# A change to a kernel

A Trainium2 kernel in raw Bass. Each change is traced through the code before it is run; then its result is given, and at the end why.

## The inputs

The reference program's inputs, by name, type and shape:

~~~text
x: float32 [16, 256, 128]
ctx_768: float32 [16, 64, 96]
mask_1x1xSxS2_bk0: bool [1, 1, 256, 64]
g_xattn: float32 [4]
g_ffn: float32 [4]
L0_xattn_Wq: float32 [128, 512]
L0_xattn_Wk: float32 [96, 512]
L0_xattn_Wv: float32 [96, 512]
L0_xattn_Wo: float32 [512, 128]
L0_xattn_bo: float32 [128]
L0_ffn_gate_w: float32 [8, 128]
L0_ffn_down_w: float32 [8, 64, 128]
L0_ffn_down_b: float32 [8, 64]
L0_ffn_up_w: float32 [8, 128, 64]
L0_ffn_up_b: float32 [8, 128]
L1_xattn_wq: float32 [128, 128]
L1_xattn_bq: float32 [128]
L1_xattn_wk: float32 [96, 128]
L1_xattn_bk: float32 [128]
L1_xattn_wv: float32 [96, 128]
L1_xattn_bv: float32 [128]
L1_xattn_wo: float32 [128, 128]
L1_xattn_bo: float32 [128]
L1_ffn_router_w: float32 [128, 8]
L1_ffn_router_b: float32 [8]
L1_ffn_we_gate: float32 [8, 128, 128]
L1_ffn_we_up: float32 [8, 128, 128]
L1_ffn_we_down: float32 [8, 128, 128]
L2_xattn_Wq: float32 [128, 1024]
L2_xattn_Wk: float32 [96, 1024]
L2_xattn_Wv: float32 [96, 1024]
L2_xattn_Wo: float32 [1024, 128]
L2_xattn_bo: float32 [128]
L2_ffn_gate_w: float32 [8, 128]
L2_ffn_gate_bias: float32 [8]
L2_ffn_w1: float32 [8, 128, 128]
L2_ffn_w3: float32 [8, 128, 128]
L2_ffn_w2: float32 [8, 128, 128]
L2_ffn_sw1: float32 [256, 128]
L2_ffn_sw3: float32 [256, 128]
L2_ffn_sw2: float32 [128, 256]
L3_xattn_ln_gamma: float32 [128]
L3_xattn_ln_beta: float32 [128]
L3_xattn_Wq: float32 [128, 1024]
L3_xattn_Wkv: float32 [96, 2048]
L3_xattn_Wo: float32 [1024, 128]
L3_xattn_bo: float32 [128]
L3_ffn_clip_x: float32 [1]
L3_ffn_clip_down: float32 [1]
L3_ffn_w_gate: float32 [352, 128]
L3_ffn_w_up: float32 [352, 128]
L3_ffn_w_down: float32 [128, 352]
~~~

## The kernel

This version passes the check below. Parts that the changes do not touch are left out, as marked.

~~~python
from collections import namedtuple
from contextlib import ExitStack
import concourse.bass as bass
from concourse import mybir
F32 = mybir.dt.float32
BF16 = mybir.dt.bfloat16
F32R = mybir.dt.float32r
U8 = mybir.dt.uint8
I32 = mybir.dt.int32
ALU = mybir.AluOpType
ACT = mybir.ActivationFunctionType
AX = mybir.AxisListType
ds = bass.ds
P = 128
BATCHES = 16
SEQ = 256
# ... lines 17 to 19 left out
TILES = BATCHES * SEQ // P
BANK = 512
GROUPS = TILES // 4
# ... lines 23 to 30 left out
class Layer:
    def __init__(self, l, H, dh, K, before):
# ... lines 33 to 35 left out
        self.tile0 = TILES * l
        self.half0 = TILES * sum(b.halves for b in before)
# ... lines 38 to 42 left out
ATTN = []
for _l, (_heads, _dh, _rows) in enumerate([(8, 64, DC), (16, 8, DC + 1), (16, 64, DC), (16, 64, DC)]):
    ATTN.append(Layer(_l, _heads, _dh, _rows, ATTN[:]))
FIRST, LAST = -5, 36
NORM_STEPS = TILES + 5
DRAIN = range(TILES - 2, TILES + 3)
# ... lines 49 to 54 stand in the diff
SLOT = 2 * P
CAP = SPARSE * P + SLOT
SLOTS = 2 * SPARSE * P // SLOT + EXPERTS - 1
# ... lines 58 to 67 left out
SORTED = EXPERTS * CAP + (EXPERTS - 1) * SLOT
# ... lines 69 to 80 left out
DENSE = {l: dense_steps(l) for l in (1, 2)}
def part(l, last):
    return [d for d in DENSE[l] if (d.g == GROUPS - 1 and (l == 2 or d.e >= 4)) == last]
# ... lines 84 to 87 left out
def tile(l, n):
    return n if l < 2 else (n + SPARSE * (l - 1)) % TILES
# ... lines 90 to 93 left out
class Signals:
    def __init__(self, sem):
# ... lines 96 to 144 left out
        self.turned_evac = sem("turned_evac")
# ... lines 146 to 173 left out
        self.router_evac = sem("router_evac")
# ... lines 175 to 200 left out
        self.route_step = sem("route_step")
        self.x_split = sem("x_split")
        self.w_split = sem("w_split")
        self.gu_done = sem("gu_done")
# ... lines 205 to 207 left out
        self.acc_done = sem("acc_done")
# ... lines 209 to 233 left out
def opening(step):
    for t in OPENING:
        step(t, t % 4, t // 4)
def beside(step, t, between):
    step(t, t % 4, t // 4, between)
def steps(eng, step):
    for t in range(OPENING[-1] + 1, 4):
        step(t, t % 4, t // 4)
    with eng.Fori(1, 6) as i:
        for r in range(4):
# ... lines 244 to 252 stand in the diff
    k, u = (t - 12) // RG, (t - 12) % RG
    return k if u == RANK_PHASE[l] and 0 <= k < 3 else None
# ... lines 255 to 267 left out
def flamingo_program(nc, io):
    with ExitStack() as ctx:
# ... lines 270 to 275 left out
        S = [ps("S0", [P, 1024]), ps("S1", [P, 1024])]
        PT = ps("PT", [P, 1024])
        GV = ps("GV", [P, BANK])
        OX = ps("OX", [P, BANK])
        halves = lambda t: (t[:, 0:BANK], t[:, BANK:2 * BANK])
        m_banks = [halves(PT), halves(S[0])]
        n_banks = [(GV[:, :], OX[:, :]), halves(S[1])]
        x = sb("x", [P, TILES, D])
        xnT_wide = sb("xnT", [P, SPARSE + TILES * P])
# ... lines 285 to 300 left out
        ident_bf = sb("ident_bf", [P, P], BF16)
        ones = sb("ones", [P, P])
# ... lines 303 to 355 left out
        lg = sb("lg", [P, TILES, 8])
        ra = sb("ra", [P, TILES, 8])
        rb = sb("rb", [P, TILES, 8])
        oh1 = sb("oh1", [P, TILES, 8])
        oh2 = sb("oh2", [P, TILES, 8])
        m1 = sb("m1", [P, TILES])
        m2 = sb("m2", [P, TILES])
        r1 = sb("r1", [P, TILES])
        r2 = sb("r2", [P, TILES])
        xn2T = ra[:, :, :].rearrange("p t e -> p (t e)").rearrange("p (n t) -> p n t", n=2)
        gate = sb("gate", [P, RG, 8])
        tri = sb("tri", [P, P], BF16)
        ones_bf = sb("ones_bf", [P, P], BF16)
        base_row = sb("base_row", [1, RG, 8])
        slot_row = sb("slot_row", [8, 32])
        picked_bf = sb("picked_bf", [P, RG, 8], BF16)
        seen = sb("seen", [P, 4, 8], BF16)
        w_second = sb("w_second", [P, 3, RG])
        slots_of = sb("slots_of", [8, 3, 32])
        slots_bf = sb("slots_bf", [8, 32], BF16)
        slot_f = sb("slot_f", [1, 4, 32])
# ... lines 377 to 397 left out
        ys = arena[:, 7168:8192].rearrange("p (n q d) -> p n q d", n=Y_RING, q=2)
        x_sorted = nc.dram_tensor("x_sorted", (SORTED, ROW), F32, kind="Internal").ap()
# ... lines 400 to 405 stand in the diff
        q_max = sb("q_max", [P, 8])
        q_inv = sb("q_inv", [P, 8])
# ... lines 408 to 431 left out
        k0 = {1: 0, 2: len(DENSE[1])}
# ... lines 433 to 440 left out
        def _(sp):
# ... lines 442 to 466 left out
            attention_weights(ATTN[0])
# ... lines 468 to 494 left out
            attention_weights(ATTN[1])
# ... lines 496 to 502 left out
            attention_weights(ATTN[2])
# ... lines 504 to 542 left out
        def _(pool):
            pool.memset(ident[:, :], 0.0).then_inc(s.consts_made, 1)
            pool.memset(ones[:, :], 1.0).then_inc(s.consts_made, 1)
# ... lines 546 to 559 left out
            pool.tensor_copy(ident_bf[:, :], ident[:, :]).then_inc(s.consts2, 1)
# ... lines 561 to 564 left out
            def rank_constants():
                pool.memset(ones_bf[:, :], 1.0).then_inc(s.rank_consts, 1)
                pool.memset(row_d[:, :], 1.0).then_inc(s.rank_consts, 1)
                pool.memset(seen[:, :, :], 0.0).then_inc(s.rank_consts, 1)
                pool.iota(base_row[:, :, :], pattern=[[0, RG], [CAP, 8]], base=0, channel_multiplier=0,
                          allow_small_or_imprecise_dtypes=True).then_inc(s.rank_consts, 1)
                pool.iota(slot_row[:, :], pattern=[[1, 32]], base=0, channel_multiplier=0,
# ... lines 572 to 576 left out
                pool.tensor_copy(tri[:, :], row_d[:, :]).then_inc(s.rank_consts, 1)
            def scatter(l, k, v, which=(0, 1)):
                a = ATTN[l]
                if v == 0 and 0 in which:
                    if l == 1 and k == 0:
                        pool.wait_ge(s.filled, 2 * FILLS * 16)
                    done(pool, s.slot_y, SLOTS * (l - 1) - 1)
                    pool.wait_ge(s.xn2_done, a.tile0 + RG * k + RG)
                    pool.wait_ge(s.route_step, PICK0[l] + PICK_OPS[l] * k + TAILED[l])
                    pool.wait_ge(s.pos_step, POS_OPS * (3 * (l - 1) + k + 1))
                if v == 4 and 0 in which:
                    pool.wait_ge(s.scattered1, 16 * (SPARSE * (l - 1) + RG * k + RG))
                    pool.tensor_copy(token_rows[l][:, RG * k:RG * k + RG, D:ROW], w_second[:, k, :].unsqueeze(2)).then_inc(s.second_tail, 1)
                    pool.wait_ge(s.second_tail, 3 * (l - 1) + k + 1)
                pick, sm = v // 4, (s.scattered1, s.scattered2)[v // 4]
                for n in (RG * k + 2 * (v % 4) + w for w in which):
                    pool.indirect_dma_start(x_sorted, bass.IndirectOffsetOnAxis(ap=pos[l][:, pick, n:n + 1], axis=0),
                                            token_rows[l][:, n, :], None).then_inc(sm, 16)
# ... lines 595 to 604 left out
            def attention(a):
                def deviations(t, r):
                    first, second = is_tile(t + 4), is_tile(t - 1)
                    if first:
# ... lines 609 to 611 left out
                    if not first and not second:
                        return
                    kinds = slice(0 if first else 1, 2 if second else 1)
# ... lines 615 to 618 left out
                    else:
                        if first:
# ... lines 621 to 623 left out
                        pool.wait_ge(s.rstd_step, NORM_STEPS * 3 + min(t + 5, TILES) + max(t, 0))
                    pool.tensor_tensor(inverse[:, r, kinds, 1], inverse[:, r, kinds, 0], neg_half[:, :].to_broadcast(wide), ALU.pow).then_inc(s.rstd_done, 1)
                def step(t, r, i, between=None):
# ... lines 627 to 638 left out
                    if a.l in (1, 2) and t >= SCATTER_FROM[a.l]:
                        scatter(a.l, (t - SCATTER_FROM[a.l]) // 8, (t - SCATTER_FROM[a.l]) % 8, (0,))
# ... lines 641 to 656 left out
                    if chunks and 0 <= t + 2 < chunks:
# ... lines 658 to 660 left out
                        if a.l == 2:
                            pool.wait_ge(s.gu_done, k0[2])
# ... lines 663 to 668 left out
                            gather_second(a.l - 1, t + 2)
                    if a.l == 1 and t in (32, 35):
# ... lines 671 to 679 stand in the diff
            def split(high, low, src, sm, n):
                pool.tensor_copy(high, src).then_inc(sm, 1)
                pool.wait_ge(sm, n + 1)
                pool.tensor_tensor(low, src, high.bitcast(F32), ALU.subtract).then_inc(sm, 1)
            def split_tokens(l, g):
                par = g % 2
                pool.wait_ge(s.xT2_evac, TILES * l + 4 * g + 4)
                split(xh[:, par, :], xl[:, par, :], xnT[:, g * BANK:g * BANK + BANK], s.x_split, splits_before(l, g) - 2)
# ... lines 688 to 710 left out
            step = attention(ATTN[0])
            opening(step)
            steps(pool, step)
            pool.wait_ge(s.g_done, ATTN[1].gfill0)
            pool.wait_ge(s.attn_w_loaded, W_LOADS[1])
            pool.tensor_copy(wq1, wq_in[:, 0:P]).then_inc(s.wq1_copied, 1)
            pool.wait_ge(s.out_done, TILES)
# ... lines 718 to 728 left out
            pool.wait_ge(s.m_evac, ATTN[2].mn0)
            step = attention(ATTN[1])
            opening(step)
            straight(step)
            for v in range(8):
                pool.wait_ge(s.gu_done, v + 1)
                scatter(1, 2, v)
            slots(1)
            step = attention(ATTN[2])
# ... lines 738 to 748 stand in the diff
            step = attention(ATTN[3])
            opening(step)
            straight(step)
# ... lines 752 to 767 left out
        def _(act):
# ... lines 769 to 776 left out
            def prep(a, between=None):
                K = a.K
                if between:
                    between()
# ... lines 781 to 812 left out
            def attention(a):
                routed, rt0 = a.l in (1, 2), TILES * (a.l - 1)
                def step(t, r, i, between=None):
# ... lines 816 to 828 left out
                    if is_tile(n):
# ... lines 830 to 834 left out
                        if a.l == 3:
                            act.activation(dst, OX[:, 0:P], ACT.Identity, scale=ln_g[:, :], bias=ln_b[:, :]).then_inc(s.xT_evac, 1)
                        else:
                            act.activation(dst, OX[:, 0:P], ACT.Copy).then_inc(s.xT_evac, 1)
                    n = t - 3
                    if is_tile(n):
                        done(act, s.xT2_done, a.tile0 + n)
                        dst = xn2T[:, (r + 1) % 2, :] if a.l == 1 and n < SPARSE else xnT[:, ds(n * P, P)]
                        act.activation(dst, OX[:, P:2 * P], ACT.Copy, accum_out=token_sum[:, ds(n, 1)] if a.l == 0 else None).then_inc(s.xT2_evac, 1)
                    if routed and is_tile(t - 4):
                        done(act, s.router_done, rt0 + t - 4)
                        act.activation(lg[:, ds(t - 4, 1), :].rearrange("p a e -> p (a e)"), OX[:, 3 * P:3 * P + 8],
                                       ACT.Copy).then_inc(s.router_evac, 1)
                    if routed and ranked(a.l, t) is not None:
# ... lines 849 to 851 left out
                        act.activation(rk.rearrange("p t e -> p (t e)"), OX[:, 3 * P + 8:3 * P + 72], ACT.Copy).then_inc(s.rank_evac, 1)
# ... lines 853 to 885 left out
                    if is_tile(n):
                        for k in range(a.halves):
                            done(act, s.turned, a.half0 + a.halves * n + k)
                            if not a.small:
                                done(act, s.out_done, a.tile0 + n - 2)
                            act.activation(pT[:, r % 2, BANK * k:BANK * k + BANK], PT[:, BANK * k:BANK * k + BANK],
                                           ACT.Copy).then_inc(s.turned_evac, 1)
# ... lines 893 to 896 left out
                    if between:
                        between()
# ... lines 899 to 906 left out
            prep(ATTN[0], gates)
            step = attention(ATTN[0])
# ... lines 909 to 915 left out
            act.activation(w0T[:, :, :].rearrange("p a b -> p (a b)"), PT[0:8, 0:3 * BATCHES], ACT.Copy).then_inc(s.f0_T_evac, 1)
            act.wait_ge(s.f0_cols, 1)
            act.activation(w0col[:, :, :].rearrange("p a b -> p (a b)"), PT[:, BANK:BANK + 2 * BATCHES], ACT.Copy).then_inc(s.f0_cols_evac, 1)
            act.activation(table[:, :], eps[:, :], ACT.Gelu).then_inc(s.table_warm, 1)
            step1 = attention(ATTN[1])
# ... lines 921 to 931 left out
            def fold_evac(a, n):
# ... lines 933 to 936 left out
                for e in range(2):
# ... lines 938 to 944 stand in the diff
                    act.activation(silu[:, d.k % 2, :], S[0][:, BANK * (d.k % 2):BANK * (d.k % 2) + BANK], ACT.Silu).then_inc(s.silu_done, 1)
                def high(j):
                    J = SLOTS * (l - 1) + j
# ... lines 948 to 955 stand in the diff
                high(0)
                high(1)
                for j in range(SLOTS):
                    J = SLOTS * (l - 1) + j
                    act.wait_ge(s.slot_gu, J + 1)
                    done(act, s.slot_hid, J - 2)
                    act.activation(slot_silu[:, j % 2, :], slot_bank(j)[:, 0:SLOT], ACT.Silu).then_inc(s.slot_silu, 1)
                    if j + 2 < SLOTS:
                        high(j + 2)
                last = part(l, True)
                one(last[0])
                for n, d in enumerate(last):
                    def next_one():
                        if n + 1 < len(last):
                            one(last[n + 1])
                    if d.e in OPENING_EXPERT[l]:
                        beside(step, OPENING_EXPERT[l][d.e], next_one)
                    else:
                        next_one()
# ... lines 975 to 983 stand in the diff
                act.activation(wq3[:, q, :, :].rearrange("p c n -> p (c n)"), S[q % 2][:, 0:384], ACT.Copy).then_inc(s.q_evac, 1)
# ... lines 985 to 997 left out
            def silu_of(g, c):
                done(act, s.gu3_done, 3 * g + c)
                done(act, s.h3_done, 3 * (g - 1) + c)
                src = S[0][:, BANK * c:BANK * c + BANK] if c < 2 else PT[:, 0:BANK]
# ... lines 1002 to 1034 left out
        def _(dve):
# ... lines 1036 to 1048 left out
            def attention(a):
# ... lines 1050 to 1056 left out
                def step(t, r, i, between=None):
# ... lines 1058 to 1081 left out
                    if is_tile(t - 1):
# ... lines 1083 to 1087 left out
                        elif a.l == 3:
                            dve.scalar_tensor_tensor(out=xt, in0=OX[:, 2 * P:3 * P], scalar=mask_row[:, (r + 1) % 2:(r + 1) % 2 + 1], in1=xt,
                                                     op0=ALU.add, op1=ALU.add).then_inc(s.x_done, 1)
                        else:
                            dve.tensor_tensor(xt, OX[:, 2 * P:3 * P], xt, ALU.add).then_inc(s.x_done, 1)
# ... lines 1093 to 1174 left out
            def after():
                dve.wait_ge(s.route_step, route_count[0])
# ... lines 1177 to 1254 left out
            def routing1(k, at):
                L = lg[:, RG * k:RG * k + RG, :]
                if at == (0, 0):
                    dve.wait_ge(s.router_evac, RG * k + RG)
# ... lines 1259 to 1313 left out
            def routing2(k, at):
                L = lg[:, RG * k:RG * k + RG, :]
                if at == (0, 0):
                    done(dve, s.route_exp, 4 + k - 1)
                    dve.wait_ge(s.router_evac, TILES + RG * k + RG)
# ... lines 1319 to 1406 left out
            prep(ATTN[0])
            step = attention(ATTN[0])
# ... lines 1409 to 1411 left out
            dve.tensor_scalar(bq_scaled[:, :], bq_in[:, :], ATTN[1].scale, None, ALU.mult).then_inc(s.bq_made, 1)
# ... lines 1413 to 1420 left out
            dve.wait_ge(s.xT2_evac, TILES)
# ... lines 1422 to 1425 left out
            one, two, rv = oh1[0:16, 0, :], oh2[0:16, 0, :], rev[0:16, :]
            first, second, total, e2 = (v[0:16, 0:1] for v in (m1, m2, r1, r2))
            W12, T12 = lg[0:16, 3, 0:2], lg[0:16, 3, 2:4]
            route(dve.tensor_reduce(first, OX[0:16, 0:8], AX.X, ALU.max))
            route(dve.tensor_scalar(E0, OX[0:16, 0:8], first, 1.0 / SEQ, ALU.subtract, ALU.mult))
# ... lines 1431 to 1433 left out
            route(dve.tensor_scalar(one, A0, T12[:, 0:1], None, ALU.is_equal))
            route(dve.scalar_tensor_tensor(out=B0, in0=one, scalar=-BIG, in1=E0, op0=ALU.mult, op1=ALU.add))
# ... lines 1436 to 1444 left out
            route(dve.reciprocal(first, total))
            route(dve.tensor_scalar(W12[:, 0:1], first, tg[0:16, 4:5], None, ALU.mult))
            route(dve.tensor_tensor(W12[:, 1:2], W12[:, 0:1], e2, ALU.mult))
            route(dve.tensor_scalar(Z0, one, W12[:, 0:1], None, ALU.mult))
# ... lines 1449 to 1466 left out
            def add0(b):
                done(dve, s.down0_done, b)
                xb = x[:, 2 * b:2 * b + 2, :].rearrange("p t d -> p (t d)")
                dve.tensor_tensor(xb, PT[:, BANK * (b % 2):BANK * (b % 2) + SEQ], xb, ALU.add).then_inc(s.x0_done, 1)
            for b in range(3):
                up_weights(b)
            step1 = attention(ATTN[1])
# ... lines 1474 to 1484 left out
            straight(step1)
            q = link(dve, s.q_step, [0])
            def weight_scales(e):
# ... lines 1488 to 1500 left out
                if e == 6:
                    q(dve.tensor_scalar(sig[:, :], sig[:, :], 1.0, None, ALU.add))
# ... lines 1503 to 1520 stand in the diff
                slots_count(dve.tensor_scalar(slot_start[:, :], slot_f[:, 3, :], float(SLOT), None, ALU.mult))
                slots_count(dve.tensor_scalar(slot_expert[:, :], slot_f[:, 0, :], float(EXPERTS - 1), None, ALU.min))
                slots_stage[0] += 3
            slots_stage = [0]
            def last_routing1(product):
                L = lg[:, 24:32, :]
                dve.wait_ge(s.router_evac, TILES)
                dve.wait_ge(s.route_exp, 3)
                add_router_bias(L)
# ... lines 1530 to 1536 stand in the diff
                mark(dve.tensor_tensor(pick_a, one8, b8(w8[:, 0, :]), ALU.mult))
                after()
                mark(dve.tensor_tensor(pick_b, two8, b8(w8[:, 1, :]), ALU.mult))
                after()
                mark(dve.tensor_tensor(gate[:, :, :], pick_a, pick_b, ALU.add))
            def last_routing2():
# ... lines 1543 to 1545 left out
                dve.wait_ge(s.router_evac, 2 * TILES)
                dve.wait_ge(s.route_exp, 7)
                after()
                mark(dve.tensor_reduce(max8, L, AX.X, ALU.max))
                after()
                mark(dve.tensor_tensor(less8, L, b8(max8), ALU.subtract))
            def last_gates2(stage):
                if stage == 0:
                    dve.wait_ge(s.route_exp, 8)
                    after()
                    mark(dve.tensor_reduce(s1, exp8, AX.X, ALU.add))
                    after()
                    mark(dve.reciprocal(r8, s1))
                    after()
                    mark(dve.tensor_tensor(key_sc, exp8, b8(r8), ALU.mult))
                    after()
                    mark(dve.tensor_tensor(key8, key_sc, gbias[:, :].unsqueeze(1).to_broadcast([P, RG, 8]), ALU.add))
                elif stage == 1:
                    for i in range(4):
                        top_two(i, key8)
                elif stage == 2:
                    for i in range(4, 8):
                        top_two(i, key8)
                elif stage == 3:
                    for i in range(8, 11):
                        top_two(i, key8)
                elif stage == 4:
                    after()
                    mark(dve.tensor_tensor(pick_b, one8, two8, ALU.add))
                    after()
# ... lines 1576 to 1582 stand in the diff
                    b = d.k % 2
                    dve.tensor_tensor(hid[:, b, :], S[1][:, BANK * b:BANK * b + BANK], silu[:, b, :], ALU.mult).then_inc(s.hid_done, 1)
                def gather(d):
                    if not d.closes:
                        return
                    done(dve, s.down_done, d.k)
                    done(dve, s.acc_done, d.a - 1)
                    for q in range(4):
                        n = 4 * d.g + q
                        scalar = tg[:, 6:7] if d.e == 9 else gate[:, n - SPARSE, d.e:d.e + 1]
                        xt = x[:, tile(l, n), :]
                        ins = dve.scalar_tensor_tensor(out=xt, in0=PT[:, BANK * d.half + P * q:BANK * d.half + P * q + P],
                                                       scalar=scalar, in1=xt, op0=ALU.mult, op1=ALU.add)
                    ins.then_inc(s.acc_done, 1)
# ... lines 1597 to 1600 left out
                def slot_product(j):
# ... lines 1602 to 1604 left out
                    dve.tensor_tensor(slot_hid[:, j % 2, :], slot_bank(j)[:, SLOT:2 * SLOT], slot_silu[:, j % 2, :], ALU.mult).then_inc(s.slot_hid, 1)
                def slot_gated(j):
                    J = SLOTS * (l - 1) + j
                    dve.wait_ge(s.slot_down, J + 1)
                    if J >= Y_RING:
                        dve.wait_ge(s.y_stored[J % Y_RING], 16 * (J // Y_RING))
# ... lines 1611 to 1631 stand in the diff
                low(0)
                low(1)
# ... lines 1634 to 1642 left out
                last = part(l, True)
                product(last[0])
                for n, d in enumerate(last):
                    def product_gather():
                        if n + 1 < len(last):
                            product(last[n + 1])
                        gather(d)
                    if d.e in OPENING_EXPERT[l]:
                        beside(step, OPENING_EXPERT[l][d.e], product_gather)
                    else:
                        product_gather()
# ... lines 1654 to 1662 stand in the diff
            dve.wait_ge(s.amax_x_done, TILES)
            dve.tensor_reduce(amax1[:, 0:1], amax_x[:, :], AX.X, ALU.max).then_inc(s.amax_done, 1)
# ... lines 1665 to 1673 left out
            def product(g, c):
                done(dve, s.silu3_done, 3 * g + c)
                src = S[1][:, BANK * c:BANK * c + BANK] if c < 2 else PT[:, BANK:2 * BANK]
                dve.scalar_tensor_tensor(out=hid3[:, c, ds(g * BANK, BANK)], in0=src, scalar=gscale[:, 3 + c:4 + c],
                                         in1=silu3[:, c, :], op0=ALU.mult, op1=ALU.mult).then_inc(s.h3_done, 1)
# ... lines 1679 to 1683 left out
            for c in range(3):
                product(0, c)
            with dve.Fori(1, GROUPS) as g:
                product(g, 0)
                maximum(g - 1)
                product(g, 1)
                product(g, 2)
# ... lines 1691 to 1707 left out
            def scale_y(g):
# ... lines 1709 to 1711 left out
                dve.tensor_tensor(y[:, r, :, :], PT[:, BANK * r:BANK * r + BANK].rearrange("p (t d) -> p t d", d=D),
# ... lines 1713 to 1722 left out
        def _(pe):
            def mm(out, lhsT, rhs, start=True, stop=True):
                return pe.matmul(out, lhsT, rhs, start=start, stop=stop)
            def keep_busy(count, bank):
                for _ in range(count):
                    mm(bank[:, 0:P], ones[:, :], ones[:, :])
            pe.wait_ge(s.consts_made, 2)
            keep_busy(WARM_UP, OX)
# ... lines 1731 to 1736 left out
            keep_busy(WARM_WEIGHTS, OX)
# ... lines 1738 to 1757 left out
            def fold(a, n):
                q, K = n // 2, a.K
                if n == 0:
                    pe.wait_ge(s.attn_w_loaded, W_LOADS[a.l])
                    pe.wait_ge(s.router_evac, TILES * (a.l - 1))
# ... lines 1763 to 1773 left out
            def rank(l, k):
# ... lines 1775 to 1782 left out
                mm(out, ones[0:1, :], base_row[:, :, :], start=False).then_inc(s.rank_done, 1)
# ... lines 1784 to 1788 left out
            def attention(a):
                H, K = a.H, a.K
                routed, rt0 = a.l in (1, 2), TILES * (a.l - 1)
                def step(t, r, i, between=None):
# ... lines 1793 to 1824 left out
                    elif is_tile(t + 3) or is_tile(t - 3) or (routed and is_tile(t - 4)):
                        if isinstance(t, int):
                            done(pe, s.x_done, a.tile0 + min(t - 1, TILES - 1))
                            if not is_tile(t - 1):
                                done(pe, s.xT_evac, a.tile0 + min(t + 2, TILES - 1))
                                done(pe, s.xT2_evac, a.tile0 + max(min(t - 4, TILES - 1), -1))
                                if routed:
                                    done(pe, s.router_evac, rt0 + max(t - 5, -1))
# ... lines 1833 to 1836 left out
                    if routed and is_tile(t - 4):
# ... lines 1838 to 1841 left out
                        mm(OX[:, 3 * P:3 * P + 8], left, router_w[:, :] if a.l == 1 else gwT[:, 1, :]).then_inc(s.router_done, 1)
                    if routed and ranked(a.l, t) is not None:
                        rank(a.l, ranked(a.l, t))
                    if is_tile(t + 3):
                        pe.wait_ge(s.xn_done, a.tile0 + t + 4)
                        pe.transpose(OX[:, 0:P], xn[:, (r + 3) % 2, :], ident[:, :]).then_inc(s.xT_done, 1)
                    if is_tile(t - 3):
                        pe.wait_ge(s.xn2_done, a.tile0 + t - 2)
                        src = token_rows[a.l][:, t - 3, 0:D] if routed and t - 3 < SPARSE else xn2[:, (r + 1) % 2, :]
                        pe.transpose(OX[:, P:2 * P], src, ident[:, :]).then_inc(s.xT2_done, 1)
                    def output1():
                        out = GV[:, 0:P]
                        pe.wait_ge(s.attn_evac, t)
                        mm(out, ones[0:1, :], bo_in[0:1, 1, :], stop=False)
# ... lines 1856 to 1864 left out
                    def heads1():
                        pe.wait_ge(s.v_evac, a.fill0 + 2 * (2 * i + r // 2) + 2)
                        done(pe, s.x_done, a.tile0 + t - 1)
                        for c in range(8):
                            if c % 4 == 0:
                                done(pe, s.turned_evac, a.half0 + 2 * t + c // 4)
# ... lines 1871 to 1912 left out
                    def turn(k):
                        pe.wait_ge(s.probs_done, a.tile0 + t + 1)
                        done(pe, s.turned_evac, a.half0 + a.halves * (t - 1) + k)
                        for c in range(4):
                            o = BANK * k + P * c
                            ins = pe.transpose(PT[:, o:o + P], probs[:, r, o:o + P], ident[:, :])
                        ins.then_inc(s.turned, 1)
                    def output():
# ... lines 1921 to 1926 left out
                        if routed and is_tile(t - 4):
                            pe.wait_ge(s.router_evac, rt0 + t - 3)
                        if routed and ranked(a.l, t) is not None:
                            pe.wait_ge(s.rank_evac, 3 * (a.l - 1) + ranked(a.l, t) + 1)
                        for c in range(a.C):
                            if c % 4 == 0:
                                done(pe, s.turned_evac, a.half0 + a.halves * t + c // 4)
                            ins = mm(OX[:, 2 * P:3 * P], pT[:, r % 2, P * c:P * c + P], V[:, (r // 2) % 2, P * c:P * c + P],
                                     start=(c == 0), stop=(c == a.C - 1))
                        ins.then_inc(s.out_done, 1)
                    if isinstance(t, int) and t in DRAIN:
# ... lines 1938 to 1944 stand in the diff
                    if is_tile(t) and a.halves == 2:
# ... lines 1946 to 1954 left out
                    if between:
                        between()
# ... lines 1957 to 1965 left out
            prep(ATTN[0])
            pe.wait_ge(s.add_row_made, 2)
            step = attention(ATTN[0])
# ... lines 1969 to 1971 left out
            pe.wait_ge(s.xT2_evac, TILES)
            pe.wait_ge(s.f0_loaded, F0)
            pe.wait_ge(s.small_loaded, SMALL)
            pe.wait_ge(s.n_evac, ATTN[2].mn0)
            keep_busy(WARM_POOLED, S[1])
            pe.wait_ge(s.route_step, ROUTE["pooled"])
            mm(OX[0:16, 0:8], pooled[:, :], gwT[:, 0, :]).then_inc(s.f0_logits, 1)
# ... lines 1979 to 1984 left out
            for n, v in enumerate((oh1[0:16, 0, :], oh2[0:16, 0, :], lg[0:16, 2, :])):
                ins = pe.transpose(PT[0:8, 16 * n:16 * n + 16], v, ident[0:16, 0:16])
            ins.then_inc(s.f0_gates_T, 1)
            pe.wait_ge(s.f0_T_evac, 1)
            for k in range(2):
                rows = slice(BN * k, BN * k + BN)
                mm(PT[rows, BANK:BANK + 16], ones[0:16, 0:BN], ra[0:16, 2 * k:2 * k + 2, :].rearrange("p a e -> p (a e)"))
                ins = mm(PT[rows, BANK + 16:BANK + 32], db_in[:, :], w0T[:, k, :])
            ins.then_inc(s.f0_cols, 1)
            pe.wait_ge(s.f0_idx, 1)
            pe.wait_ge(s.m_evac, ATTN[2].mn0)
# ... lines 1996 to 2001 left out
            def down0(b):
# ... lines 2003 to 2006 left out
                mm(PT[:, o:o + SEQ].rearrange("p (q d) -> p q d", q=2), w0T[:, 2, b:b + 1].to_broadcast([8, P]),
                   upb_in[:, :].unsqueeze(1).to_broadcast([8, 2, D]), stop=False)
                for q in range(2):
                    ins = mm(PT[:, o + P * q:o + P * q + P], h0[:, b % 4, P * q:P * q + P], wu_sel[:, b, :], start=False, stop=q == 1)
                ins.then_inc(s.down0_done, 1)
            pe.wait_ge(s.wq1_copied, 1)
            step1 = attention(ATTN[1])
            for b in range(3):
                up0(b)
            for b in range(BATCHES):
# ... lines 2017 to 2022 left out
                else:
# ... lines 2024 to 2044 stand in the diff
                    pe.wait_ge(s.x_split, splits_before(l, d.g))
                    high, low = xh[:, par, :], xl[:, par, :]
                    for n, sm in enumerate((s.silu_done, s.hid_done)):
                        done(pe, sm, d.k - 2)
                        cols = slice(P * (E * n + d.e), P * (E * n + d.e) + P)
                        o = S[n][:, BANK * b:BANK * b + BANK]
                        mm(o, w_low[:, cols], high, stop=False)
                        mm(o, w_high[:, cols], low, start=False, stop=False)
                        ins = mm(o, w_high[:, cols], high, start=False)
                    ins.then_inc(s.gu_done, 1)
                def down(d):
                    done(pe, s.acc_done, d.a - 2)
                    if not d.closes:
                        zero = seen[0:1, 0, 0:1]
                        mm(PT[:, BANK * d.half:BANK * d.half + BANK], zero.to_broadcast([1, P]), zero.to_broadcast([1, BANK]), stop=False)
                    done(pe, s.hid_done, d.k)
                    single = d.opens and d.closes
                    for q in range(4):
                        o = BANK * d.half + P * q
                        ins = mm(PT[:, o:o + P], hid[:, d.k % 2, P * q:P * q + P], down_w[:, P * d.e:P * d.e + P],
                                 start=single, stop=single or d.closes and q == 3)
                    ins.then_inc(s.down_done, 1)
# ... lines 2067 to 2073 left out
                def slot_gate_up(j):
# ... lines 2075 to 2079 left out
                    for n in range(2):
                        o = slot_bank(j)[:, SLOT * n:SLOT * n + SLOT]
# ... lines 2082 to 2086 left out
                def slot_out(j):
# ... lines 2088 to 2095 left out
                    for q in range(2):
                        o = BANK * (j % 2) + P * q
                        ins = mm(PT[:, o:o + P], slot_hid[:, j % 2, P * q:P * q + P], right)
# ... lines 2099 to 2115 stand in the diff
                        pe.wait_ge(s.n_evac, ATTN[l + 1].mn0 + 2)
                        turn_rows(0)
                        turn_rows(1)
                    down(d)
                slot_gate_up(0)
                for j in range(SLOTS):
# ... lines 2122 to 2125 left out
                    else:
                        gate_up(part(l, True)[0])
                    if j == 0:
                        pe.wait_ge(s.acc_done, first[-1].a + 1)
# ... lines 2130 to 2132 left out
                last = part(l, True)
                for n, d in enumerate(last):
                    def next_gate_up():
                        if n + 1 < len(last):
                            gate_up(last[n + 1])
# ... lines 2138 to 2141 left out
                    down(d)
            straight(step1)
            step2 = attention(ATTN[2])
# ... lines 2145 to 2153 stand in the diff
            pe.wait_ge(s.q_step, Q3["weights"])
            pe.wait_ge(s.q_round, 27)
# ... lines 2156 to 2161 left out
            mm(GV[:, 0:D], ones[:, :], row_d[:, :]).then_inc(s.q3_rs, 1)
            pe.wait_ge(s.q_evac, 4)
            def gate_up3(g):
                done(pe, s.xq_made, g)
                rhs = xq[:, ds(g, 1), :].rearrange("p a t -> p (a t)")
                for c in range(3):
                    done(pe, s.silu3_done, 3 * (g - 1) + c)
                    mm(S[0][:, BANK * c:BANK * c + BANK] if c < 2 else PT[:, 0:BANK], wq3[:, 0, c, :], rhs)
                    done(pe, s.h3_done, 3 * (g - 1) + c)
                    mm(S[1][:, BANK * c:BANK * c + BANK] if c < 2 else PT[:, BANK:2 * BANK], wq3[:, 1, c, :], rhs).then_inc(s.gu3_done, 1)
# ... lines 2172 to 2174 left out
            def down3(g, r):
# ... lines 2176 to 2178 left out
                for q in range(4):
                    for c in range(3):
                        ins = mm(PT[:, BANK * r + P * q:BANK * r + P * q + P], hq[:, r, c, P * q:P * q + P], wq3[:, 2, c, :],
# ... lines 2182 to 2244 left out
~~~

## The check

Each version is built for the chip and then run in the instruction-level simulator with its race detector on. The run must end, and the outputs must be finite and agree with the reference within bounds. A version can fail by a data race, a semaphore race, a deadlock, NaN or inf, wrong values, a read of memory that it has not written, or a refusal by the build. The simulator fills memory that was never written with NaN and refuses most reads of bytes that still belong to an earlier tile. The race detector takes semaphore waits and drains, with what follows from them, as order. Queue order serves between TensorE's matmuls and transposes, except in the row-tile case below; on another engine it does not order a compute instruction's write after an earlier compute instruction's read, whatever the distance. It also counts as data races, when nothing orders them, two engines on one PSUM bank and 32-partition quadrant, reads included; two matmuls from different row tiles of one tiling mode into one bank and quadrant; and two Pool instructions in which different Q7 cores both read or both write the same 16 partitions, the cores being counted from each operand's start partition. A wait on an engine's compute instruction covers its earlier compute instructions. Most reads of SBUF or PSUM bytes last written under another tensor's name are refused, padding included.

## Change 1, to the kernel above

~~~diff
--- before.py
+++ after.py
@@ -49,6 +49,8 @@
 OPENING = (-5, -4, -3)
 OPENING_EXPERT = {1: {4: -5, 5: -4, 6: -3}, 2: {4: -5, 6: -4, 8: -3}}
 FOLD_EXPERT = {0: 0, 2: 1, 4: 2, 6: 3}
+EARLY = {31: (0,), 32: (1, 2), 33: (3, 4), 34: (5, 6), 35: (7,)}
+EARLY_UNITS = 8
 BIAS_EXPERT = 3
 SPARSE = 24
 RG = 8
@@ -244,9 +246,12 @@
             step(4 * i + r, r, i)
     for t in range(24, LAST):
         step(t, t % 4, t // 4)
-def straight(step):
-    for t in range(OPENING[-1] + 1, LAST):
+def straight(step, until=LAST):
+    for t in range(OPENING[-1] + 1, until):
         step(t, t % 4, t // 4)
+def drain_beside(step, units):
+    for t in EARLY:
+        step(t, t % 4, t // 4, lambda: units(EARLY[t]))
 def is_tile(n):
     return not isinstance(n, int) or 0 <= n < TILES
 def ranked(l, t):
@@ -400,6 +405,8 @@
         y_sorted = nc.dram_tensor("y_sorted", (SORTED, D), F32, kind="Internal").ap()
         def slot_bank(j):
             return (S[0][:, 0:BANK], S[1][:, 0:BANK], S[0][:, BANK:2 * BANK], S[1][:, BANK:2 * BANK])[j % 4]
+        def counts_bank(l):
+            return PT[:, BANK:2 * BANK] if l == 1 else OX
         def turn_bank(j):
             return (GV, OX)[j % 2][:, 0:SLOT]
         q_in = sb("q_in", [P, 3, 3, P])
@@ -671,9 +678,12 @@
                         split_tokens(1, 6 + t // 35)
                     if a.l in (1, 2) and t >= SCATTER_FROM[a.l]:
                         scatter(a.l, (t - SCATTER_FROM[a.l]) // 8, (t - SCATTER_FROM[a.l]) % 8, (1,))
+                    if a.l == 2 and 28 <= t < 30:
+                        pool.wait_ge(s.gu_done, k0[2])
+                        split_tokens(2, t - 28)
                     if a.l == 2 and 32 <= t < 34:
-                        pool.wait_ge(s.gu_done, k0[2])
-                        split_tokens(2, t - 32)
+                        pool.wait_ge(s.gu_done, k0[2] + 2 * (t - 31))
+                        split_tokens(2, t - 30)
                     if a.l == 3 and 19 <= t < 28:
                         round_weights(t - 19)
                 return step
@@ -738,11 +748,12 @@
             opening(step)
             straight(step)
             pending = [(1, v) for v in range(LAST - SCATTER_FROM[2] - 8, 8)] + [(2, v) for v in range(8)]
-            for g in range(2, 8):
+            for g in range(4, 8):
                 pool.wait_ge(s.gu_done, k0[2] + 2 * (g - 1))
                 split_tokens(2, g)
                 if g < 6:
-                    scatter(2, *pending[g - 2])
+                    scatter(2, *pending[2 * g - 8])
+                    scatter(2, *pending[2 * g - 7])
             for k, v in pending[4:]:
                 scatter(2, k, v)
             slots(2)
@@ -938,7 +949,7 @@
                     ins = act.activation(by_parity[:, e, :, :], (GV, OX)[e][0:DC, :].rearrange("p (c d) -> p c d", d=D),
                                          ACT.Copy if out is M else ACT.Identity, scale=scale)
                 ins.then_inc(sm, 1)
-            def moe(l, step):
+            def moe(l, step, drained=None):
                 def one(d):
                     done(act, s.gu_done, d.k)
                     done(act, s.hid_done, d.k - 2)
@@ -948,8 +959,11 @@
                     act.wait_ge(s.rowsT_done, J + 1)
                     done(act, s.slot_gu, J - 2)
                     act.activation(xs_high[:, j % 2, :], turn_bank(j), ACT.Copy).then_inc(s.rows_high, 1)
+                first = part(l, False)
+                if drained:
+                    drain_beside(drained, lambda ns: [one(first[n]) for n in ns])
                 last_route_exponential(l)
-                for d in part(l, False):
+                for d in first[EARLY_UNITS if drained else 0:]:
                     one(d)
                     if d.g == 6 and d.e in FOLD_EXPERT:
                         fold_evac(ATTN[l + 1], FOLD_EXPERT[d.e])
@@ -975,9 +989,9 @@
             straight(step1)
             step2 = attention(ATTN[2])
             moe(1, step2)
-            straight(step2)
+            straight(step2, min(EARLY))
             step3 = attention(ATTN[3])
-            moe(2, step3)
+            moe(2, step3, step2)
             straight(step3)
             for q in range(3):
                 act.wait_ge(s.q_done, q + 1)
@@ -1503,18 +1517,18 @@
                     q(dve.reciprocal(sig[:, :], sig[:, :]))
                     q(dve.tensor_scalar(sig[:, :], sig[:, :], 1.0 / QMAX, None, ALU.mult))
             slots_count = link(dve, s.slots_step, [0])
-            def count_slots():
+            def count_slots(l):
                 done(dve, s.slots_done, slots_stage[0])
-                slots_count(dve.tensor_scalar(slots_of[:, 0, :], PT[0:8, BANK:BANK + 32], 0.5 * SLOT - 0.5, 1.0 / SLOT, ALU.add, ALU.mult))
+                slots_count(dve.tensor_scalar(slots_of[:, 0, :], counts_bank(l)[0:8, 0:32], 0.5 * SLOT - 0.5, 1.0 / SLOT, ALU.add, ALU.mult))
                 slots_count(dve.tensor_scalar(slots_of[:, 0, :], slots_of[:, 0, :], MAGIC, -MAGIC, ALU.add, ALU.add))
                 slots_count(dve.tensor_copy(slots_bf[:, :], slots_of[:, 0, :]))
-            def slots_before():
+            def slots_before(l):
                 done(dve, s.slots_done, slots_stage[0] + 1)
-                slots_count(dve.tensor_tensor(slots_of[:, 1, :], PT[0:8, BANK + 32:BANK + 64], slot_row[:, :], ALU.is_le))
+                slots_count(dve.tensor_tensor(slots_of[:, 1, :], counts_bank(l)[0:8, 32:64], slot_row[:, :], ALU.is_le))
                 slots_count(dve.tensor_tensor(slots_of[:, 2, :], slots_of[:, 1, :], slots_of[:, 0, :], ALU.mult))
-            def slot_table():
+            def slot_table(l):
                 done(dve, s.slots_done, slots_stage[0] + 2)
-                slots_count(dve.tensor_copy(slot_f[:, 0:2, :], PT[0:1, BANK + 64:BANK + 128].rearrange("p (a n) -> p a n", a=2)))
+                slots_count(dve.tensor_copy(slot_f[:, 0:2, :], counts_bank(l)[0:1, 64:128].rearrange("p (a n) -> p a n", a=2)))
                 slots_count(dve.scalar_tensor_tensor(out=slot_f[:, 2, :], in0=slot_f[:, 0, :], scalar=float(CAP // SLOT), in1=slot_f[:, 1, :],
                                                      op0=ALU.mult, op1=ALU.subtract))
                 slots_count(dve.tensor_tensor(slot_f[:, 3, :], slot_f[:, 2, :], slot_row[0:1, :], ALU.add))
@@ -1530,7 +1544,7 @@
                 for i in range(11):
                     top_two(i, L)
                 gap()
-                slots_before()
+                slots_before(1)
                 dve.wait_ge(s.route_exp, 4)
                 pair_weights(1, w8[:, 0, :], w8[:, 1, :])
                 after()
@@ -1576,7 +1590,7 @@
                     mark(dve.tensor_tensor(pick_a, pick_b, key_sc, ALU.mult))
                     after()
                     mark(dve.tensor_scalar(gate[:, :, :], pick_a, tg[:, 6:7], None, ALU.mult))
-            def moe(l, step):
+            def moe(l, step, drained=None):
                 def product(d):
                     done(dve, s.silu_done, d.k)
                     done(dve, s.down_done, d.k - 2)
@@ -1611,21 +1625,33 @@
                     dve.tensor_tensor(ys[:, J % Y_RING, :, :], PT[:, BANK * (j % 2):BANK * (j % 2) + SLOT].rearrange("p (q d) -> p q d", q=2),
                                       xs[:, J % X_RING, :, D:ROW].to_broadcast([P, 2, D]), ALU.mult).then_inc(s.slot_y, 1)
                 first = part(l, False)
-                count_slots()
+                start = 0
+                def early(ns):
+                    for n in ns:
+                        product(first[n])
+                        if n:
+                            gather(first[n - 1])
+                if drained:
+                    drain_beside(drained, early)
+                    start = EARLY_UNITS - 1
+                count_slots(l)
                 if l == 1:
                     last_routing1(None)
                 else:
                     last_routing2()
-                    slots_before()
-                product(first[0])
+                    slots_before(2)
+                if not drained:
+                    product(first[0])
                 for n, d in enumerate(first):
+                    if n < start:
+                        continue
                     if n + 1 < len(first):
                         product(first[n + 1])
                     gather(d)
-                    if n == 0:
-                        slot_table()
-                    if l == 2 and n in (1, 3, 5, 7, 9):
-                        last_gates2((n - 1) // 2)
+                    if n == start:
+                        slot_table(l)
+                    if l == 2 and 0 <= n - 7 < 5:
+                        last_gates2(n - 7)
                     if d.g == 6 and d.e == BIAS_EXPERT:
                         dve.wait_ge(s.v_done, ATTN[l].fill0 + BATCHES * ATTN[l].halves)
                         prep(ATTN[l + 1])
@@ -1654,9 +1680,9 @@
                 dve.wait_ge(s.acc_done, last[-1].a + 1)
             step2 = attention(ATTN[2])
             moe(1, step2)
-            straight(step2)
+            straight(step2, min(EARLY))
             step3 = attention(ATTN[3])
-            moe(2, step3)
+            moe(2, step3, step2)
             straight(step3)
             q3 = link(dve, s.q3_step, [0])
             dve.wait_ge(s.xT2_evac, 4 * TILES)
@@ -1938,7 +1964,7 @@
                         pe.wait_ge(s.sub_done, a.tile0 + TILES - 1)
                         if a.l == 0 and t == 31:
                             keys1()
-                        else:
+                        elif not between:
                             keep_busy(WARM_DRAIN, S[0][:, 0:P] if a.l else S[1][:, 0:P])
                     if is_tile(t):
                         turn(0)
@@ -2024,21 +2050,22 @@
                     batch()
             pe.wait_ge(s.x0_done, BATCHES)
             slot_down = [pe.alloc_register(f"slot_down{n}") for n in range(4)]
-            def moe(l, step):
+            def moe(l, step, drained=None):
                 E = ffn_tiles[l]
+                counts = counts_bank(l)
                 down_w = down_weights[l]
                 slots0 = SLOTS * (l - 1)
                 def count_slots(stage):
                     if stage == 0:
                         pe.wait_ge(s.route_step, PICK0[l] + PICK_OPS[l] * 2 + (16 if l == 1 else 20))
-                        ins = mm(PT[0:8, BANK:BANK + 32], seen[:, 3, :], ones_bf[:, 0:32])
+                        ins = mm(counts[0:8, 0:32], seen[:, 3, :], ones_bf[:, 0:32])
                     elif stage == 1:
                         pe.wait_ge(s.slots_step, 10 * (l - 1) + 3)
-                        mm(PT[0:8, BANK + 32:BANK + 64], tri[0:8, 0:8], slots_bf[:, :], stop=False)
-                        ins = mm(PT[0:8, BANK + 32:BANK + 64], ident_bf[0:8, 0:8], slots_bf[:, :], start=False)
+                        mm(counts[0:8, 32:64], tri[0:8, 0:8], slots_bf[:, :], stop=False)
+                        ins = mm(counts[0:8, 32:64], ident_bf[0:8, 0:8], slots_bf[:, :], start=False)
                     else:
                         pe.wait_ge(s.slots_step, 10 * (l - 1) + 5)
-                        ins = mm(PT[0:1, BANK + 64:BANK + 128].rearrange("p (a n) -> p a n", a=2), ones[0:8, 0:1], slots_of[:, 1:3, :])
+                        ins = mm(counts[0:1, 64:128].rearrange("p (a n) -> p a n", a=2), ones[0:8, 0:1], slots_of[:, 1:3, :])
                     ins.then_inc(s.slots_done, 1)
                 def gate_up(d):
                     par, b = d.g % 2, d.k % 2
@@ -2099,17 +2126,34 @@
                     ins.then_inc(s.slot_down, 1)
                 pe.wait_ge(s.w_split, 16 if l == 1 else 36)
                 first = part(l, False)
+                start = 0
+                def early(ns):
+                    for n in ns:
+                        gate_up(first[n])
+                        if n == 1:
+                            pe.wait_ge(s.turned_evac, ATTN[l + 1].half0)
+                        if n:
+                            down(first[n - 1])
+                if drained:
+                    drain_beside(drained, early)
+                    start = EARLY_UNITS - 1
+                    pe.wait_ge(s.router_evac, 2 * TILES)
                 count_slots(0)
-                gate_up(first[0])
-                count_slots(1)
+                if not drained:
+                    gate_up(first[0])
+                    count_slots(1)
                 for n, d in enumerate(first):
+                    if n < start:
+                        continue
                     if n + 1 < len(first):
                         gate_up(first[n + 1])
-                    if n == 0:
+                    if n == start and drained:
+                        count_slots(1)
+                    if n == start + (1 if drained else 0):
                         count_slots(2)
                     if d.g == 6 and d.e in FOLD_EXPERT:
                         fold(ATTN[l + 1], FOLD_EXPERT[d.e])
-                    if n == 1:
+                    if n == start + (2 if drained else 1):
                         pe.wait_ge(s.slots_step, 10 * l)
                     if n + 1 == len(first):
                         pe.wait_ge(s.m_evac, ATTN[l + 1].mn0 + 2)
@@ -2145,9 +2189,9 @@
             moe(1, step2)
             pe.wait_ge(s.hid_done, k0[2])
             pe.wait_ge(s.add_row_made, 4)
-            straight(step2)
+            straight(step2, min(EARLY))
             step3 = attention(ATTN[3])
-            moe(2, step3)
+            moe(2, step3, step2)
             pe.wait_ge(s.hid_done, k_end)
             pe.wait_ge(s.add_row_made, 6)
             straight(step3)
~~~

### Trace

1. Hunks in order.
- Constants: `EARLY` maps steps 31–35 to units 0–7; `EARLY_UNITS = 8`.
- `straight` gains `until`; `drain_beside` runs steps 31–35 with units as `between`.
- `counts_bank(l)`: PT's second bank for layer 1, OX for layer 2.
- Pool step: token splits of groups 0, 1 move to t=28, 29; groups 2, 3 go to t=32, 33 with waits on `gu_done`.
- Pool after the steps: groups 4–7, two scatters for each of groups 4 and 5.
- ACT `moe`: units 0–7 inside the drain, the rest from unit 8; calls changed.
- DVE slot counting reads `counts_bank(l)`; semaphore `slots_step`.
- DVE `moe`: early products and gathers, `start = 7`, `last_gates2` moved from n = 1, 3, 5, 7, 9 to n = 7..11; calls changed.
- PE: `keep_busy` is skipped when `between` is given; early gate-ups and downs; counts in OX; the stages of `count_slots` shift.

2. Coverage of steps and units. `straight(step2, min(EARLY))` runs -2..30 and the drain runs 31..35, so each step to LAST-1 runs once. PE early issues gate_up 0..7 and down 0..6; its loop from n=7 issues gate_up(8), down(7). DVE early issues products 0..7 and gathers 0..6; its loop starts with product(8), gather(7). ACT slices `first[8:]`. Pool still runs all its steps in `straight(step)`. The lambda is called inside the same trip, so `t` is current. No unit is lost or doubled.

3. Can Pool's splits deadlock with PE? The printed waits give two units per group for g < 6. At t=32 Pool waits for `k0[2] + 2`, units 0 and 1, issued by PE in steps 31 and 32. Unit 4 needs group 2 and is issued in PE step 33. At t=33 Pool waits for four units; unit 3 is in PE step 33, and unit 6 needs group 3 only in step 34. Group 4 waits for 6 and group 7 for 12, which is every unit of groups 0–5. Parity reuse is therefore covered: group g waits for all gate-ups of g-2. `pending[2 * g - 8]` and `pending[2 * g - 7]` give indices 0–3, and `pending[4:]` follows.

4. Does gate_up(0) overwrite live scores in S[1] at step 31? The retained `sub_done` wait covers only 31 tiles, but `turn(0)` is issued first and waits `probs_done, a.tile0 + t + 1`, tile 31's probabilities, which depend on reading its scores. The lines that make those probabilities are left out; the dependency closes it as far as printed. PT: `pe.wait_ge(s.turned_evac, ATTN[l + 1].half0)` stands before down(0), so every ACT read of PT for layer 2 is complete.

5. Unit chain in step 32. PE: gate_up(1), down(0) after hid 0, gate_up(2) after silu 0 and hid 0, down(1) after hid 1. ACT: one(1), one(2), the second after hid 0. DVE: product(1), product(2) after down 0, gather(1) after down 1. No cycle. Later triples have the same form; unit 7 in step 35 needs down(5), issued in step 34. Gather 1 writes x for n=0..3, while step 32's residual add writes tile 31; these are different tiles.

6. Counts in OX. ACT's last OX read is covered by `pe.wait_ge(s.router_evac, 2 * TILES)`; DVE's residual add is covered by the `x_done` waits at the top of PE's steps. Stage 1 waits `slots_step` 13, after DVE's read of columns 0:32; stage 2 waits 15, after the `is_le` read. `slots_step` 20 is waited for at n=9, and the first fold into OX comes with g=6 at n=12. DVE `slot_table` at n=7 needs count_slots(2) from PE's n=8, which needs gate_up(9): silu 7 and hid 7, both early. Bank sharing and order close.

7. Does DVE block itself before stage 1? DVE `slots_before(2)` needs PE's count_slots(1), after gate_up(8), which needs hid 6 and group 4's split. Pool splits group 4 after six units. ACT's last exponential needs only DVE's `last_routing2`, already issued. No cycle.

8. Moved gates. `last_gates2(n - 7)` puts stage 4 at n=11. Its last line writes `gate`: `mark(dve.tensor_scalar(gate[:, :, :], pick_a, tg[:, 6:7], None, ALU.mult))`. Twelve units cover groups 0–5, so unit 12 opens group 6. Unit order follows e: layer 1's split at `d.e >= 4` and the opening experts 4, 6, 8 in step order both need it. So unit 12 is expert 0. Each expert below 8 has its own gate, so it must close alone, as `single = d.opens and d.closes` allows. `gather(12)` then reads `gate[:, 0..3, 0:1]`. Does any wait cover the write?

9. DVE order by hand: n=11 is product(12), gather(11), gate write; n=12 is product(13), gather(12). No `after()` follows the write.
- product(13) waits silu 13 and down 11. ACT one(13) waits gu 13 and hid 11; gate_up(13) waits silu 11, hid 11 and a token split. down(11) waits hid 11. All of these name DVE work before the write.
- gather(12) waits down 12, which needs hid 12: product(12) is issued before the gate write. `done(dve, s.acc_done, d.a - 1)` names gather(11), also before it.
- PE's `fold` at n=12 has partly left-out lines; its printed waits are weight loads and `router_evac`.

So no printed wait has the gate write behind it.

10. Was it ordered before? Then stage 4 was at n=9; product(11) followed at n=10, and product(13) waits down 11, which waits hid 11, whose increment is on product(11), after the gate write. That covered it. The move from 9 to 11 removes precisely this chain; the first product after the write is now 13, and nothing waits for hid 13 before gather(12).

11. Does DVE queue order serve instead? The Trainium skill's VectorE page states that the drain between DVE operations does not make a same-engine read-after-write safe, and that a per-partition scalar read with no semaphore can be stale; an intervening operation removed the staleness in its measurement. Here product(13) stands between, so real values may well be right, but the check takes only semaphore waits and drains as order on this engine. The read of `gate` as a scalar is unordered against its write.

12. Earlier stages: stage 4 opens with `after()` and stage 0 waits `route_exp` 8, issued by ACT before one(8); the body of `top_two` is left out, though it is already called back to back. Layer 1 keeps `start = 0` and its old order.

13. Weighing: the drain interleave, the parity reuse and the OX counts hold. The gate write at n=11 against gather(12)'s scalar read is unordered on every schedule by the printed waits. Left-out fold lines are the remaining doubt. The forecast is a data race on `gate` within the DVE queue.

Verdict before the run: it fails with a data race (chance of passing: 22 in 100).

### Result

The version failed with a data race.

~~~text
RaceCondition: Single-core race (core 0)
READ(gate) without proper synchronization with prior op WRITE(gate) which is DVE instruction #1636, but this READ is only synchronized with DVE instructions through #1635.
Prior Instruction I-11041 : DVE TensorScalarPtr wait:S[route_step]>=197 out=[dt.float32@gate_set:[[64, 128], [1, 64]]] in=[dt.float32@rb_set:[[256, 128], [1, 64]], dt.float32@tg_set+6:[[8, 128], [1, 1]]] op0=AluOpType.mult reverse0=False op1=AluOpType.bypass reverse1=False apply_transpose=False is_tensor_scalar_addr=False is_scalar_tensor_tensor=False is_tensor_tensor_scan=False negate_second_output=False  update:S[route_step]++1
Current Instruction I-11047 : DVE TensorScalarPtr wait:S[acc_done]>=22 out=[dt.float32@x_set+2048:[[4096, 128], [1, 128]]] in=[dt.float32@PT_set:[[1024, 128], [1, 128]], dt.float32@gate_set:[[64, 128], [1, 1]], dt.float32@x_set+2048:[[4096, 128], [1, 128]]] op0=AluOpType.mult reverse0=False op1=AluOpType.add reverse1=False apply_transpose=False is_tensor_scalar_addr=False is_scalar_tensor_tensor=True is_tensor_tensor_scan=False negate_second_output=False 
~~~

## Trying a fix

Steps 8 to 10 found this fault. Instruction #1636 writes `gate`; the reader takes `gate_set` column 0 with `x_set+2048`, tile 16, so it is `gather(12)`. Its `acc_done` wait at 22 reaches only #1635. A wait for the write's own `route_step` increment would order the two, and `after()` supplies it.

~~~diff
--- before.py
+++ after.py
@@ -1591,4 +1591,5 @@
                     after()
                     mark(dve.tensor_scalar(gate[:, :, :], pick_a, tg[:, 6:7], None, ALU.mult))
+                    after()
             def moe(l, step, drained=None):
                 def product(d):
~~~

The write waits for `route_step` 197 and raises it to 198; the added wait for 198 stands before `product(13)` and every gather that reads `gate`. It adds no increment, so other counts stay, and it waits only for DVE work already issued, so no cycle arises. The risk is a later fault in layer 2's folds or slots that the first race hid; the traced bank sharing and unit order make a pass likely. Chance of passing: 84 in 100.

The patched version passed the check.

The run confirms that `after()` closes the race and uncovers no second fault; the patched version was not run on a chip. It cures the fault; it also makes product(13), which does not read `gate`, wait for the write. "Its `acc_done` wait at 22 reaches only #1635": the write's own wait, `route_step` 197, gives that reach; `gather(11)` precedes stage 4. "every gather that reads `gate`" holds for layer 2 only.

## Why change 1 failed

By the check's text, DVE queue order does not order this read after the write; a semaphore wait or drain must. Before the change, hid 11 carried that order, because product(11) followed the write.

On the chip, the VectorE page measured stale per-partition scalars between consecutive operations, and one intervening operation removed that. Product(13) intervened in the failing version, so likely only the checker objects; not run.

The trace in hindsight. Steps 8 to 10 decided it, and they hold. Step 9 left PE's `fold` partly open because its lines are left out; the result settles that they supply no order for this read. Step 4 relied on unprinted lines between the scores and `probs_done`, and step 12 on the unprinted body of `top_two`. The patched version keeps the drain interleave, the OX counts and the parity reuse, which supports the closings of steps 3 to 7 for the check.

To carry over. When a write is moved later in a software-pipelined loop, recount which semaphore increment or drain first covers it and whether the first reader is ordered after that. A margin of two units can vanish even though both instructions stay on one VectorE queue.
